# A change to a kernel

A Trainium2 kernel in raw Bass. Each change is traced through the code before it is run; then its result is given, and at the end why.

## The kernel

This version passes the check below. Parts that the changes do not touch are left out, as marked.

~~~python
from contextlib import ExitStack
import numpy as np
import concourse.bass as bass
from concourse import mybir
ALU = mybir.AluOpType
ACT = mybir.ActivationFunctionType
AX_X = mybir.AxisListType.X
F32 = mybir.dt.float32
F16 = mybir.dt.float16
BF16 = mybir.dt.bfloat16
I32 = mybir.dt.int32
U32 = mybir.dt.uint32
P = 128
def moe_gnn_program(nc, x, src, dst, edge_weight, gW1, gb1, gW2, gb2, geps, goffset, gscale,
                    Wr, br, ln_g, ln_b, W1, b1, W2, b2, out):
    N, D = x.shape
    E = src.shape[0]
    NE, _, H = W1.shape
    KC, HC = D // P, H // P
    NT = (N + P - 1) // P
    LAST = N - (NT - 1) * P
    NB = NT
    U = 8
# ... lines 24 to 28 left out
    S0 = (C0 + extra + U - 1) // U * U
    C1 = EC - C0
    S1 = (C1 + extra + U - 1) // U * U
    assert C1 == S0 and S1 <= 256
# ... lines 33 to 45 stand in the diff
    with ExitStack() as ctx:
        def sb(name, shape, dt):
            return ctx.enter_context(nc.sbuf_tensor(name, shape, dt))
        def sem(name):
            return ctx.enter_context(nc.semaphore(name))
        bank = [ctx.enter_context(nc.psum_tensor(f"bank{i}", [P, 512], F32)) for i in range(8)]
        Wall = sb("Wall", [P, 2 * NE * WE], F16)
        RA = sb("RA", [P, NT * D], F32)
        RB = sb("RB", [P, NT * D], F32)
        gbuf = sb("gbuf", [P, U, D], F32)
        stage = sb("stage", [P, KC * H], F32)
        W2BASE = NE * WE
        def f32view(t, at, n):
            return t[:, 2 * at:2 * (at + n)].bitcast(F32)
# ... lines 60 to 71 stand in the diff
        e_cum = Wall[:, NBC:2 * NBC]
        e_pos = Wall[:, 2 * NBC:4 * NBC].bitcast(F32)
        PAY = 5
        epay = RB[:, 0:EC * PAY].rearrange("p (c k) -> p c k", k=PAY)
        e16 = RB[:, 0:EC * PAY].bitcast(F16).rearrange("p (c k two) -> p c k two", k=PAY, two=2)
        eb16 = RB[:, 0:EC * PAY].bitcast(BF16).rearrange("p (c k two) -> p c k two", k=PAY, two=2)
        nwords, wwords = e16[:, :, 2, :], eb16[:, :, 3, :]
        at = EC * PAY
        SR = U
        lo_hot = RB[:, at:at + SR * P // 2].bitcast(F16).rearrange("p (s n) -> p s n", s=SR)
        at += SR * P // 2
        lo_node = RB[:, at:at + SR * P].rearrange("p (s n) -> p s n", s=SR)
        at += SR * P
        lo_wt = RB[:, at:at + SR * P].rearrange("p (s n) -> p s n", s=SR)
        at += SR * P
        lo_rest = RB[:, at:at + SR * P // 2].bitcast(BF16).rearrange("p (s n) -> p s n", s=SR)
        at += SR * P // 2
        hi16 = RB[:, at:at + SR * SMAX // 2].bitcast(F16).rearrange("p (s n) -> p s n", s=SR)
        at += SR * SMAX // 2
        assert at <= NT * D
        rec_i, rec_f = [], []
        at = w2f + 2 * NT * D
        for c in range(2):
            rec_i.append(f32view(Wall, at, SLOTS[c]).bitcast(I32))
# ... lines 96 to 102 stand in the diff
        xhi, xlo, hhi, hlo, h32, ysb = [], [], [], [], [], []
        for q in range(2):
            for lst, n in ((xhi, D // 2), (xlo, D // 2), (hhi, H // 2), (hlo, H // 2)):
                lst.append(RA[:, at:at + n].bitcast(F16))
                at += n
            h32.append(RA[:, at:at + H])
            at += H
# ... lines 110 to 119 stand in the diff
        upto = sb("upto", [32, 32], F32)
        iota_i = RA[:, 0:256].bitcast(I32)
        iota_f = sb("iota_f", [P, P], F32)
        iota_h = sb("iota_h", [P, 256], F16)
        tile_at = sb("tile_at", [P, NT], F32)
        part_i = sb("part_i", [P, 1], F32)
        zero_h = sb("zero_h", [P, 256], F16)
        one_h = sb("one_h", [P, 1], F16)
        one_b = sb("one_b", [3, P], BF16)
        Sw = sb("Sw", [P, 4, P], F32)
        pay_slot = sb("pay_slot", [P, 2, HALF, PAY], F32)
        idx_slot = sb("idx_slot", [P, U], I32)
        rec_slot = sb("rec_slot", [P, 2, HALF, 2], F32)
        blk_tab = [sb(f"blk_tab{c}", [1, SLOTS[c] // HALF], I32) for c in range(2)]
        exp_tab = sb("exp_tab", [1, FT], I32)
        biasT = sb("biasT", [P, P], F32)
        b1T = sb("b1T", [P, NE * HC], F32)
        b2raw = gbuf[0:3, :, :].rearrange("p a d -> p (a d)")
        b2rows = stage[0:3, 0:NE * D // 2].bitcast(BF16)
        eps1 = sb("eps1", [P, 1], F32)
        Wr_sb = sb("Wr_sb", [P, KC, NE], F32)
        br_bc = sb("br_bc", [P, NE], F32)
# ... lines 142 to 147 stand in the diff
        at = NT * 6
        cnt, cprev, first = (small[:, at + 32 * k:at + 32 * (k + 1)] for k in range(3))
        at += 96
# ... lines 151 to 153 left out
        blk_row = stage[0:1, 1600:1600 + SMAX]
        assert at + P <= 4 * P
        pos_u = sb("pos_u", [P, RC], I32)
        gate = sb("gate", [P, 2, NT], F32)
        rows_in = stage[:, 0:P]
        ei = [stage[:, (k + 1) * 400:(k + 1) * 400 + EC].bitcast(I32) for k in range(3)]
# ... lines 160 to 167 left out
        lg = rslice(0, NT * NE).rearrange("p (t e) -> p t e", e=NE)
# ... lines 169 to 177 left out
        r_pos = stage[:, 512:512 + NE * RC]
        pos_f = stage[:, 1024:1024 + RC]
        bwork = stage[0:3, NE * D // 2:NE * D]
        edges_in = sem("edges_in")
        x_loaded = sem("x_loaded")
# ... lines 183 to 189 stand in the diff
        small_in = sem("small_in")
        const_done = sem("const_done")
        dve_step = sem("dve_step")
# ... lines 193 to 213 left out
        recs_taken = sem("recs_taken")
# ... lines 215 to 219 left out
        agg_mm = sem("agg_mm")
# ... lines 221 to 223 left out
        w_done = sem("w_done")
        b1_mm = sem("b1_mm")
        b1_free = sem("b1_free")
        mlp_in = sem("mlp_in")
        t_mm = sem("t_mm")
        t_out = sem("t_out")
        h1_mm = sem("h1_mm")
        h1_out = sem("h1_out")
        h2_mm = sem("h2_mm")
        h2_out = sem("h2_out")
# ... lines 234 to 240 stand in the diff
        lg_mm = sem("lg_mm")
        top_ready = sem("top_ready")
        exp_done = sem("exp_done")
# ... lines 244 to 264 left out
        def _(sp):
            pcols = EC_FULL
            rows = E // pcols
            rest = E - rows * pcols
            sp.wait_ge(const_done, 1)
            for a, t in ((src, e_src), (dst, e_dst), (edge_weight, ew)):
                sp.dma_start(t[0:rows, 0:pcols], a[0:rows * pcols].rearrange("(p c) -> p c", c=pcols)
                             ).then_inc(edges_in, 16)
                sp.dma_start(t[rows:rows + 1, 0:rest], a[rows * pcols:E].rearrange("(p c) -> p c", p=1)
# ... lines 274 to 279 left out
            sp.dma_start(rows_in[64:80, :], ln_g.rearrange("e (c p) -> (e c) p", p=P)).then_inc(small_in, 16)
            sp.dma_start(rows_in[80:96, :], ln_b.rearrange("e (c p) -> (e c) p", p=P)).then_inc(small_in, 16)
            sp.dma_start(rows_in[96:98, :], gb1.rearrange("(c p) -> c p", p=P)).then_inc(small_in, 16)
# ... lines 283 to 288 stand in the diff
            zrow = zero_h[:, :].bitcast(F32)
            for h in range(2):
                sp.dma_start(xs_d[:, h * P:(h + 1) * P].rearrange("(t p) d -> p t d", p=P),
                             zrow.rearrange("p (a d) -> p a d", a=1).to_broadcast([P, FT, P])).then_inc(xs_zeroed, 16)
            sp.wait_ge(recs_taken, 1)
# ... lines 294 to 296 left out
            with sp.Fori(0, NE) as e:
                sp.wait_ge(b1_mm, 2 * e + 2)
                sp.wait_ge(w_done, 2 * e + 2)
                sp.dma_start(stage[:, :].rearrange("p (a c h) -> p a c h", a=1, c=KC),
                             w1_v[:, bass.ds(e, 1), :, :]).then_inc(staged, 16)
            sp.wait_ge(b1_mm, 2 * NE + 2)
            with sp.Fori(0, PREP2) as e:
# ... lines 304 to 316 stand in the diff
            sp.dma_start(b2raw, b2.rearrange("e d -> (e d)").partition_broadcast(3)).then_inc(b2_in, 16)
            with sp.Fori(0, NE - PREP2) as e:
                sp.wait_ge(w_done, 2 + 2 * NE + 2 * PREP2 + 2 * e)
                sp.dma_start(stage[:, :].rearrange("p (a c d) -> p a c d", a=1, c=HC),
                             w2_v[:, bass.ds(e + PREP2, 1), :, :]).then_inc(staged, 16)
# ... lines 322 to 326 left out
            with sp.Fori(0, FT // XR - 1) as i:
# ... lines 328 to 337 left out
            for t in range(NT):
                n = P if t < NT - 1 else LAST
                sp.wait_ge(combined, 2 * (t + 1))
                sp.dma_start(out[t * P:t * P + n, :], x1[0:n, t, :]).then_inc(out_done, 16)
            sp.wait_ge(out_done, 16 * NT)
        @block.gpsimd
        def _(pool):
            steps = [0]
            def link(ins):
                steps[0] += 1
                ins.then_inc(pool_step, 1)
                pool.wait_ge(pool_step, steps[0])
# ... lines 350 to 352 left out
            pool.nop().then_inc(const_done, 1)
            link(pool.memset(x_in[:, NT - 1, :], 0.0))
            pool.nop().then_inc(const_done, 1)
# ... lines 356 to 375 left out
            pool.nop().then_inc(const_done, 1)
            pool.wait_ge(xl_stored, 32)
            def gathers(tiles, before):
                with pool.Fori(0, tiles // U) as i:
                    for j in range(U):
                        if j % 2 == 0:
                            pool.wait_ge(idx_ready, before // 2 + 4 * i + j // 2 + 1)
                        pool.wait_ge(agg_mm, before + U * i + j + 1)
                        pool.sem_inc(slot_claimed, 1)
                        pool.indirect_dma_start(
                            out=gbuf[:, j, :], out_offset=None, in_=xl_d,
                            in_offset=bass.IndirectOffsetOnAxis(ap=idx_slot[:, j:j + 1].bitcast(U32), axis=0),
                        ).then_inc(gathered[j], 16)
            gathers(S0, 0)
# ... lines 390 to 399 stand in the diff
                    n = P if t < NT - 1 else LAST
                    pool.indirect_dma_start(
                        out=xs_d, out_offset=bass.IndirectOffsetOnAxis(
                            ap=pos_u[0:n, k * NT + t:k * NT + t + 1].bitcast(U32), axis=0),
                        in_=xn[0:n, t, :], in_offset=None).then_inc(scattered, 16)
# ... lines 405 to 418 left out
        def _(pe):
            mm = nc.tensor.matmul
            pe.nop().then_inc(sort_mm, SR)
            pe.nop().then_inc(b1_mm, 2)
            pe.nop().then_inc(agg_mm, U)
            pe.nop().then_inc(ft_mm, 2)
            pe.nop().then_inc(up_mm, 4)
            pe.nop().then_inc(down_mm, 2)
            pe.wait_ge(const_done, 3)
            misc = bank[7]
            def prefixes(nth, B, S):
                pe.wait_ge(counts_ready, nth)
                mm(misc[:, 0:B], above[:, :], cnt[:, 0:B], start=True, stop=True)
                mm(misc[:, 32:32 + B], ones[:, :], cnt[:, 0:B], start=True, stop=True)
                mm(misc[0:B, 64:65], cnt[:, 0:B], ones[:, 0:1], start=True, stop=True).then_inc(counts_mm, 1)
                pe.wait_ge(room_ready, nth)
                mm(misc[0:B, 96:97], upto[0:B, 0:B], room_f[0:B, 32:33], start=True, stop=True).then_inc(ends_mm, 1)
                pe.wait_ge(past_ready, nth)
                mm(misc[0:1, 128:128 + S], one_h32[0:B, :], past[0:B, 0:S], start=True, stop=True).then_inc(table_mm, 1)
# ... lines 438 to 442 left out
            nc.tensor.transpose(misc[:, 0:P], rows_in, ident[:, :]).then_inc(bias_mm, 1)
# ... lines 444 to 454 left out
            def agg_step(g, gi, j):
# ... lines 456 to 458 left out
                mm(bank[5 + j % 2][:, 0:D], Sw[:, j % 4, :], gbuf[:, j, :], start=True, stop=True).then_inc(agg_mm, 1)
# ... lines 460 to 463 left out
            pe.wait_ge(recs_taken, 1)
# ... lines 465 to 469 left out
            with pe.Fori(0, NE) as e:
                for a in range(2):
                    for j in range(U):
                        agg_step(S0 + U * (2 * e + a) + j, 16 * (S0 // U + 2 * e + a + 1), j)
                    pe.wait_ge(staged, 16 * (e + 1))
                    pe.wait_ge(b1_free, 2 * e + a + 1)
                    for hc in range(HC // 2):
                        for kc in range(KC):
                            w = kc * H + (HC // 2 * a + hc) * P
                            m = mm(misc[:, hc:hc + 1], stage[:, w:w + P],
                                   biasT[:, bass.ds(80 + KC * e + kc, 1)], start=kc == 0, stop=kc == KC - 1)
                    m.then_inc(b1_mm, 1)
            with pe.Fori(2 * NE, S1 // U) as i:
# ... lines 483 to 526 stand in the diff
                pe.wait_ge(fx_split, t + 1)
                for kc in range(KC):
                    m = nc.tensor.transpose(bank[6 + q % 2][:, kc * P:kc * P + P], xs[q][:, kc * P:kc * P + P], ident[:, :])
                m.then_inc(ft_mm, 1)
            def expert(t):
                return pe.value_load(exp_tab[0:1, bass.ds(t, 1)], min_val=0, max_val=NE - 1)
            def up(t, q, ex):
                e = pe.snap(ex * WE)
                pe.wait_ge(fx_split, 2 + t + 1)
                for hb in range(2):
                    pe.wait_ge(gelu_done, 2 * t + hb + 1)
                    for hc in range(HC // 2 * hb, HC // 2 * (hb + 1)):
                        o = bank[2 * q + hb][:, (hc % 4) * P:(hc % 4) * P + P]
# ... lines 540 to 559 left out
            pe.wait_ge(w_done, 2 + 4 * NE)
# ... lines 561 to 579 left out
        def _(act):
            steps = [0]
            def link(ins):
                steps[0] += 1
# ... lines 584 to 593 stand in the diff
            with act.Fori(0, NT) as t:
                act.activation(xl[:, bass.ds(t, 1), :], x_in[:, bass.ds(t, 1), :], ACT.Identity,
                               bias=nmr[:, bass.ds(t, 1)], scale=rstd[:, bass.ds(t, 1)]).then_inc(xl_done, 1)
                act.wait_ge(xl_done, t + 1)
                act.activation(acc[:, bass.ds(t, 1), :], xl[:, bass.ds(t, 1), :], ACT.Copy,
                               scale=eps1[:, 0:1]).then_inc(acc_set, 1)
            act.wait_ge(bias_mm, 1)
            act.activation(biasT[:, :], bank[7][:, 0:P], ACT.Copy).then_inc(bias_mm, 1)
            def pay(col, h):
                act.activation(pay_slot[:, h, :, :].rearrange("p c k -> p (c k)"),
                               epay.rearrange("p c k -> p (c k)")[:, bass.ds(col * PAY, HALF * PAY)], ACT.Copy).then_inc(pay_ready, 1)
            def idx(c, col, j):
                act.activation(idx_slot[:, j:j + 2], rec_i[c][:, bass.ds(col, 2)], ACT.Copy).then_inc(idx_ready, 1)
            def rec(c, col, h):
                act.activation(rec_slot[:, h, :, :].rearrange("p c k -> p (c k)"),
                               rec_f[c].rearrange("p c k -> p (c k)")[:, bass.ds(col * 2, HALF * 2)], ACT.Copy).then_inc(rec_ready, 1)
# ... lines 610 to 620 left out
            def words(col, s, rest):
# ... lines 622 to 626 left out
                act.activation(lo_wt[:, s, :], lo_hot[:, s, :], ACT.Copy, scale=pay_slot[:, h, jj, 3:4]).then_inc(words_built, 1)
# ... lines 628 to 644 left out
            act.wait_ge(recs_taken, 1)
# ... lines 646 to 662 left out
            act.wait_ge(recs_taken, 2)
            for j in range(0, U, 2):
                act.wait_ge(gathered[j], 16 * (S0 // U))
                act.wait_ge(gathered[j + 1], 16 * (S0 // U))
                idx(1, j, j)
            for h in range(2):
                act.wait_ge(sw_built, S0 - U + HALF * (h + 1))
                rec(1, HALF * h, h)
            def w1_high(m):
                act.wait_ge(staged, 16 * (m // 2 + 1))
                act.activation(Wall[:, bass.ds((m // 2) * WE + (m % 2) * H, H)], stage[:, bass.ds((m % 2) * H, H)], ACT.Copy,
                               scale=biasT[:, bass.ds(64 + m, 1)]).then_inc(w_hi, 1)
            def w2_high(m):
                act.wait_ge(staged, 16 * (NE + m // 2 + 1))
                act.activation(Wall[:, bass.ds(W2BASE + (m // 2) * WE + (m % 2) * H, H)], stage[:, bass.ds((m % 2) * H, H)],
                               ACT.Copy, scale=WSCALE).then_inc(w_hi, 1)
            def rec_loop(it0, n, work, shift):
                with act.Fori(it0, it0 + n) as i:
                    for h in range(2):
                        for j in range(HALF * h, HALF * (h + 1), 2):
                            idx_next(1, U * i, 16 * (S0 // U + i + 1), j)
                        rec_next(1, S0 + U * i + HALF * h, U * i + HALF * h, h)
                    if work:
                        work(i - shift)
# ... lines 687 to 724 stand in the diff
                act.wait_ge(ft_mm, 2 + t + 1)
                act.wait_ge(up_mm, 2 * t + 2)
                act.activation(xhi[q], bank[6 + q][:, 0:D], ACT.Copy).then_inc(fx_hi, 1)
            def gelu(t, q):
                e = act.snap(act.value_load(exp_tab[0:1, bass.ds(t, 1)], min_val=0, max_val=NE - 1) * HC)
                act.wait_ge(h_split, t + 1)
                for hb in range(2):
                    act.wait_ge(up_mm, 4 + 2 * t + hb + 1)
                    for hc in range(HC // 2 * hb, HC // 2 * (hb + 1)):
                        m = act.activation(h32[q][:, hc * P:hc * P + P], bank[2 * q + hb][:, (hc % 4) * P:(hc % 4) * P + P],
                                           ACT.Gelu, bias=b1T[:, bass.ds(e + hc, 1)], scale=1.0 / WSCALE)
# ... lines 736 to 745 left out
        def _(dve):
            steps = [0]
            def link(ins):
                steps[0] += 1
                ins.then_inc(dve_step, 1)
                dve.wait_ge(dve_step, steps[0])
            dve.nop().then_inc(agg_added, 2)
            dve.nop().then_inc(b1_free, 1)
            dve.nop().then_inc(fx_split, 2)
            dve.nop().then_inc(h_split, 2)
            dve.nop().then_inc(y_out, 2)
            dve.nop().then_inc(y_stored[0], 16)
            dve.nop().then_inc(y_stored[1], 16)
            dve.nop().then_inc(w_done, 2)
# ... lines 760 to 773 left out
            def place(nth, B, T, oh, cum, work, S, pos, table, misc=bank[7]):
# ... lines 775 to 780 left out
                dve.nop().then_inc(counts_ready, 1)
                dve.wait_ge(counts_mm, nth)
# ... lines 783 to 791 left out
                dve.nop().then_inc(room_ready, 1)
# ... lines 793 to 797 left out
                dve.wait_ge(ends_mm, nth)
                link(dve.tensor_scalar(ends[0:B, :], misc[0:B, 96:97], 1.0 / P, None, ALU.mult))
                link(dve.tensor_scalar(past[0:B, 0:S], iota_h[0:B, 0:S], ends[0:B, 0:1], None, ALU.is_ge))
                dve.nop().then_inc(past_ready, 1)
                dve.wait_ge(table_mm, nth)
                link(dve.tensor_scalar(table, misc[0:1, 128:128 + S], float(B - 1), None, ALU.min))
                return table
            def edge_places(c):
# ... lines 806 to 809 left out
                link(dve.tensor_tensor(oh, blk_h[:, c0:c0 + T].rearrange("p (a t) -> p a t", a=1).to_broadcast([P, NB, T]),
                                       iota_h[:, 0:NB].rearrange("p (b a) -> p b a", a=1).to_broadcast([P, NB, T]), ALU.is_equal))
                place(c + 1, NB, T, oh, cum, work, SLOTS[c], pos_j[:, 0:T].bitcast(F32), blk_row[:, 0:SLOTS[c]])
                four = blk_row[:, 0:SLOTS[c]].rearrange("p (g k) -> p g k", k=HALF)
                for k in range(HALF - 2, 0, -1):
                    link(dve.scalar_tensor_tensor(out=four[:, :, k], in0=four[:, :, k + 1], scalar=float(NB),
                                                  in1=four[:, :, k], op0=ALU.mult, op1=ALU.add))
                link(dve.scalar_tensor_tensor(out=blk_tab[c][:, :], in0=four[:, :, 1], scalar=float(NB),
                                              in1=four[:, :, 0], op0=ALU.mult, op1=ALU.add))
                link(dve.tensor_copy(pos_i[:, 0:T], pos_j[:, 0:T].bitcast(F32)))
                link(dve.tensor_scalar(pos_j[:, 0:T], pos_i[:, 0:T], P - 1, None, ALU.bitwise_and))
                link(dve.tensor_copy(epay[:, c0:c0 + T, 0], pos_j[:, 0:T]))
# ... lines 822 to 852 stand in the diff
                dve.wait_ge(sort_mm, c + 1)
                p_ = [pay_slot[:, h, jj, k:k + 1] for k in range(PAY)]
                dve.tensor_scalar(lo_hot[:, s, :], iota_h[:, 0:P], p_[0], None, ALU.is_equal).then_inc(hot_built, 1)
                if rest:
                    dve.tensor_scalar(lo_rest[:, s, :], iota_h[:, 0:P], p_[0], p_[4], ALU.is_equal, ALU.mult)
                dve.tensor_scalar(hi16[:, s, 0:S], iota_h[:, 0:S], p_[1], None, ALU.is_equal).then_inc(sort_built, 1)
            def records(c):
# ... lines 860 to 863 left out
                link(dve.tensor_scalar(odd, bank[1][:, 0:S], float(P), None, ALU.is_ge))
                link(dve.scalar_tensor_tensor(out=twice, in0=bank[0][:, 0:S], scalar=2.0, in1=odd, op0=ALU.mult, op1=ALU.add))
                link(dve.tensor_scalar(rec_i[c], twice, -2.0, 0.0, ALU.add, ALU.max))
                link(dve.scalar_tensor_tensor(out=rec_f[c][:, :, 0], in0=odd, scalar=-float(P), in1=bank[1][:, 0:S],
                                              op0=ALU.mult, op1=ALU.add))
# ... lines 869 to 874 stand in the diff
                    if j % HALF == 0:
                        dve.wait_ge(pay_ready, 2 * i + j // HALF + 1)
                    sort_build(U * i + j, j // HALF, j % HALF, j % SR, S0, True)
            dve.wait_ge(pay_ready, C0 // HALF + 1)
            for j in range(HALF):
                sort_build(C0 + j, 0, j, j, S1, False)
            records(0)
            dve.wait_ge(acc_set, NT)
            def sw_build(g, j):
                dve.wait_ge(agg_mm, g + 5)
                r = rec_slot[:, j // HALF, j % HALF, :]
                dve.tensor_scalar(Sw[:, j % 4, :], iota_f[:, 0:P], r[:, 0:1], r[:, 1:2], ALU.is_equal, ALU.mult).then_inc(sw_built, 1)
# ... lines 887 to 889 left out
            def agg_add(g, b, j):
                dve.wait_ge(agg_mm, U + g + 1)
                dve.wait_ge(agg_added, 2 + g)
                a = RA[:, bass.ds(b * D, D)]
                dve.tensor_tensor(a, a, bank[5 + j % 2][:, 0:D], ALU.add).then_inc(agg_added, 1)
# ... lines 895 to 917 left out
            def w1_low(m):
                dve.wait_ge(w_hi, m + 1)
                at = (m // 2) * WE + (m % 2) * H
                dve.scalar_tensor_tensor(out=Wall[:, bass.ds(at + KC * H, H)],
                                         in0=stage[:, bass.ds((m % 2) * H, H)], scalar=biasT[:, bass.ds(64 + m, 1)],
                                         in1=Wall[:, bass.ds(at, H)], op0=ALU.mult, op1=ALU.subtract).then_inc(w_done, 1)
                dve.wait_ge(b1_mm, 2 + m + 1)
                dve.tensor_tensor(b1T[:, bass.ds(m * (HC // 2), HC // 2)], biasT[:, bass.ds(m * (HC // 2), HC // 2)],
                                  bank[7][:, 0:HC // 2], ALU.add).then_inc(b1_free, 1)
            def w2_low(m):
                dve.wait_ge(w_hi, 2 * NE + m + 1)
                at = W2BASE + (m // 2) * WE + (m % 2) * H
                dve.scalar_tensor_tensor(out=Wall[:, bass.ds(at + 2 * H, H)], in0=stage[:, bass.ds((m % 2) * H, H)],
                                         scalar=WSCALE, in1=Wall[:, bass.ds(at, H)],
                                         op0=ALU.mult, op1=ALU.subtract).then_inc(w_done, 1)
            dve.wait_ge(bias_mm, 2)
            link(dve.tensor_scalar(biasT[:, 64:80], biasT[:, 64:80], WSCALE, None, ALU.mult))
            dve.nop().then_inc(g_scaled, 1)
            def agg_loop(it0, n, work, shift):
                with dve.Fori(it0, it0 + n) as i:
                    agg_steps(i, S0, 1, False, False)
                    if work:
                        work(i - shift)
# ... lines 941 to 983 stand in the diff
                link(dve.tensor_tensor(eq, lg, bc_e(topv[:, k, :]), ALU.is_lt))
                link(dve.scalar_tensor_tensor(out=cand, in0=eq, scalar=float(NE), in1=e_row, op0=ALU.mult, op1=ALU.add))
                link(dve.tensor_reduce(topi[:, k, :], cand, AX_X, ALU.min))
                link(dve.tensor_tensor(eq, e_row, bc_e(topi[:, k, :]), ALU.is_equal))
                if k == 0:
                    link(dve.scalar_tensor_tensor(out=lg, in0=eq, scalar=-3.0e38, in1=lg, op0=ALU.mult, op1=ALU.add))
                link(dve.tensor_tensor(oh[:, :, k * NT:(k + 1) * NT].rearrange("p b t -> p t b"), eq, bc_e(r_ok), ALU.mult))
            link(dve.tensor_tensor(r_e, topv[:, 1, :], topv[:, 0, :], ALU.subtract))
            dve.nop().then_inc(top_ready, 1)
# ... lines 993 to 995 left out
            dve.nop().then_inc(pos_ready, 1)
# ... lines 997 to 1000 left out
            dve.nop().then_inc(router_done, 1)
# ... lines 1002 to 1004 left out
            dve.wait_ge(w_done, 2 + 4 * NE)
# ... lines 1006 to 1019 left out
            dve.nop().then_inc(b2_ready, 1)
            dve.wait_ge(scattered, 16 * RC)
            def x_low(t, q):
                dve.wait_ge(fx_hi, t + 1)
                dve.wait_ge(up_mm, 2 * t + 2)
                dve.tensor_tensor(xlo[q], bank[6 + q][:, 0:D], xhi[q], ALU.subtract).then_inc(fx_split, 1)
            def h_parts(t, q):
# ... lines 1027 to 1030 left out
                dve.tensor_tensor(hlo[q], h32[q], hhi[q], ALU.subtract).then_inc(h_split, 1)
            def y_rows(t, q, n):
                dve.wait_ge(down_mm, 2 + t + 1)
                dve.wait_ge(y_stored[q], 16 * (n + 1))
                dve.tensor_scalar(ysb[q], bank[4 + q][:, 0:D], 1.0 / WSCALE, None, ALU.mult).then_inc(y_out, 1)
# ... lines 1036 to 1046 left out
            for t in range(NT):
                n = P if t < NT - 1 else LAST
                for k in range(KTOP):
# ... lines 1050 to 1053 left out
                    dve.scalar_tensor_tensor(out=x1[0:n, t, :], in0=gbuf[0:n, g % U, :], scalar=gate[0:n, k, t:t + 1],
                                             in1=x1[0:n, t, :], op0=ALU.mult, op1=ALU.add).then_inc(combined, 1)
# ... lines 1056 to 1070 left out
~~~

## The check

Each version is built for the chip and then run in the instruction-level simulator with its race detector on. The run must end, and the outputs must be finite and agree with the reference within bounds. A version can fail by a data race, a semaphore race, a deadlock, NaN or inf, wrong values, a read of memory that it has not written, or a refusal by the build. The simulator fills memory that was never written with NaN and refuses most reads of bytes that still belong to an earlier tile. The race detector takes semaphore waits and drains, with what follows from them, as order. Queue order serves between TensorE's matmuls and transposes, except in the row-tile case below; on another engine it does not order a compute instruction's write after an earlier compute instruction's read, whatever the distance. It also counts as data races, when nothing orders them, two engines on one PSUM bank and 32-partition quadrant, reads included; two matmuls from different row tiles of one tiling mode into one bank and quadrant; and two Pool instructions in which different Q7 cores both read or both write the same 16 partitions, the cores being counted from each operand's start partition. A wait on an engine's compute instruction covers its earlier compute instructions. Most reads of SBUF or PSUM bytes last written under another tensor's name are refused, padding included.

## Change 1, to the kernel above

~~~diff
--- before.py
+++ after.py
@@ -33,13 +33,16 @@
     COLS, SLOTS, CSTART = (C0, C1), (S0, S1), (0, C0)
     CMAX, SMAX = max(COLS), max(SLOTS)
     KTOP = 2
+    LN_EPS, GNN_EPS = 1e-5, 1e-10
     RC = KTOP * NT
     FT = (N * KTOP + NE * (P - 1)) // P
     FT += -FT % 4
     WSCALE = 32.0
     WE = 2 * KC * H
     assert WE == 2 * HC * D
-    PREP2 = NE // 2
+    PREP2 = (S1 // U - 1 - 2 * NE) // 2
+    G = 5
+    assert NT % G == 0 and 0 < PREP2 < NE
     xl_d = nc.dram_tensor("xl_d", (N, D), F32, kind="Internal").ap()
     xs_d = nc.dram_tensor("xs_d", (FT * P, D), F32, kind="Internal").ap()
     ys_d = nc.dram_tensor("ys_d", (FT * P, D), F32, kind="Internal").ap()
@@ -60,12 +63,8 @@
         w2f = W2BASE // 2
         x_in = f32view(Wall, w2f, NT * D).rearrange("p (t d) -> p t d", d=D)
         xl = f32view(Wall, w2f + NT * D, NT * D).rearrange("p (t d) -> p t d", d=D)
-        late = w2f + PREP2 * WE // 2
-        h1T = f32view(Wall, late, NT * D).rearrange("p (c n) -> p c n", c=KC)
-        xl2 = f32view(Wall, late, NT * D).rearrange("p (t d) -> p t d", d=D)
         acc = RA[:, :].rearrange("p (t d) -> p t d", d=D)
         h2, xn = acc, acc
-        aggT = RB[:, :].rearrange("p (c n) -> p c n", c=KC)
         x1 = RB[:, :].rearrange("p (t d) -> p t d", d=D)
         NBC = NB * CMAX
         e_oh = Wall[:, 0:NBC]
@@ -96,7 +95,12 @@
             at += SLOTS[c]
             rec_f.append(f32view(Wall, at, 2 * SLOTS[c]).rearrange("p (c k) -> p c k", k=2))
             at += 2 * SLOTS[c]
-        assert at <= NE * WE
+        assert w2f + PREP2 * WE // 2 <= w2f + 2 * NT * D
+        gw1 = f32view(Wall, at, KC * D).rearrange("p (c n) -> p c n", c=KC)
+        gw2 = f32view(Wall, at + KC * D, KC * D).rearrange("p (c n) -> p c n", c=KC)
+        at += 2 * KC * D
+        gb2_bc, gsc_bc, gof_bc = (f32view(Wall, at + k * D, D) for k in range(3))
+        assert at + 3 * D <= NE * WE
         XR = 4
         xs = [RA[:, q * D:(q + 1) * D] for q in range(XR)]
         at = XR * D
@@ -110,10 +114,7 @@
             ysb.append(RA[:, at:at + D])
             at += D
         assert at <= NT * D
-        gw1 = gbuf[:, 0:2, :]
-        gw2 = gbuf[:, 2:4, :]
-        gb2_bc, gsc_bc, gof_bc = gbuf[:, 4, :], gbuf[:, 5, :], gbuf[:, 6, :]
-        xT = [stage[:, q * D:(q + 1) * D] for q in range(2)]
+        aggT, h1T, xT = ([stage[:, (2 * k + q) * D:(2 * k + q + 1) * D] for q in range(2)] for k in range(3))
         ident = sb("ident", [P, P], F32)
         ones = sb("ones", [P, P], F32)
         above = sb("above", [P, P], F32)
@@ -142,6 +143,7 @@
         lnt = sb("lnt", [P, 4, NT], F32)
         rstd = sb("rstd", [P, NT], F32)
         nmr = sb("nmr", [P, NT], F32)
+        mean1 = sb("mean1", [P, NT], F32)
         ends = sb("ends", [P, 1], F32)
         small = Sw[:, :, :].rearrange("p s n -> p (s n)")
         stats = small[:, 0:NT * 6].rearrange("p (t s) -> p t s", s=6)
@@ -183,7 +185,6 @@
         stats_done = sem("stats_done")
         var_ready = sem("var_ready")
         root_done = sem("root_done")
-        scaled = sem("scaled")
         x1_done = sem("x1_done")
         hhi_done = sem("hhi_done")
         g_scaled = sem("g_scaled")
@@ -234,7 +235,8 @@
         h2_relu = sem("h2_relu")
         x_again = sem("x_again")
         x_shift = sem("x_shift")
-        ln_coef = sem("ln_coef")
+        centred = sem("centred")
+        xn_coef = sem("xn_coef")
         norm_out = sem("norm_out")
         r_mm = sem("r_mm")
         r_out = sem("r_out")
@@ -283,6 +285,11 @@
             sp.dma_start(eps1[:, :], geps.partition_broadcast(P)).then_inc(small_in, 16)
             sp.dma_start(Wr_sb[:, :, :], Wr.rearrange("(c p) e -> p c e", p=P)).then_inc(small_in, 16)
             sp.dma_start(br_bc[:, :], br.partition_broadcast(P)).then_inc(small_in, 16)
+            sp.dma_start(gw1, gW1.rearrange("(c p) n -> p c n", p=P)).then_inc(mlp_in, 16)
+            sp.dma_start(gw2, gW2.rearrange("(c p) n -> p c n", p=P)).then_inc(mlp_in, 16)
+            sp.dma_start(gb2_bc, gb2.partition_broadcast(P)).then_inc(mlp_in, 16)
+            sp.dma_start(gsc_bc, gscale.partition_broadcast(P)).then_inc(mlp_in, 16)
+            sp.dma_start(gof_bc, goffset.partition_broadcast(P)).then_inc(mlp_in, 16)
             sp.wait_ge(xl_done, NT)
             sp.dma_start(xl_d[0:FULL, :].rearrange("(t p) d -> p t d", p=P), xl[:, 0:NT - 1, :]).then_inc(xl_stored, 16)
             sp.dma_start(xl_d[FULL:N, :], xl[0:LAST, NT - 1, :]).then_inc(xl_stored, 16)
@@ -304,13 +311,7 @@
                 sp.wait_ge(w_done, 2 + 2 * NE + 2 * e)
                 sp.dma_start(stage[:, :].rearrange("p (a c d) -> p a c d", a=1, c=HC),
                              w2_v[:, bass.ds(e, 1), :, :]).then_inc(staged, 16)
-            sp.wait_ge(agg_mm, U + S0 + S1)
-            sp.dma_start(gw1, gW1.rearrange("(c p) n -> p c n", p=P)).then_inc(mlp_in, 16)
-            sp.dma_start(gw2, gW2.rearrange("(c p) n -> p c n", p=P)).then_inc(mlp_in, 16)
-            sp.dma_start(gb2_bc, gb2.partition_broadcast(P)).then_inc(mlp_in, 16)
-            sp.dma_start(gsc_bc, gscale.partition_broadcast(P)).then_inc(mlp_in, 16)
-            sp.dma_start(gof_bc, goffset.partition_broadcast(P)).then_inc(mlp_in, 16)
-            sp.wait_ge(h1_out, 8 * KC)
+            sp.wait_ge(recs_taken, 2)
             sp.dma_start(x1[:, 0:NT - 1, :], x[0:FULL, :].rearrange("(t p) d -> p t d", p=P)).then_inc(x_again, 16)
             sp.dma_start(x1[0:LAST, NT - 1, :], x[FULL:N, :]).then_inc(x_again, 16)
             sp.wait_ge(router_done, 1)
@@ -390,10 +391,12 @@
             gathers(S1, S0)
             pool.wait_ge(x_again, 32)
             pool.wait_ge(mlp_in, 80)
-            pool.tensor_tensor(x1, x1, gof_bc.rearrange("p (a d) -> p a d", a=1).to_broadcast([P, NT, D]),
-                               ALU.add).then_inc(x_shift, 1)
+            for g in range(NT // G):
+                rows = x1[:, G * g:G * (g + 1), :]
+                pool.tensor_tensor(rows, rows, gof_bc.rearrange("p (a d) -> p a d", a=1).to_broadcast([P, G, D]),
+                                   ALU.add).then_inc(x_shift, 1)
             pool.wait_ge(pos_ready, 1)
-            pool.wait_ge(norm_out, 3 * NT)
+            pool.wait_ge(norm_out, NT)
             pool.wait_ge(xs_zeroed, 32)
             for k in range(KTOP):
                 for t in range(NT):
@@ -483,44 +486,49 @@
                 for j in range(U):
                     agg_step(S0 + U * i + j, 16 * (S0 // U + i + 1), j)
             pe.wait_ge(agg_added, 2 + S0 + S1)
-            for t in range(NT):
-                if t >= 4:
-                    pe.wait_ge(t_out, t - 3)
-                for kc in range(KC):
-                    m = nc.tensor.transpose(bank[t % 4][:, kc * P:kc * P + P], acc[:, t, kc * P:kc * P + P], ident[:, :])
-                m.then_inc(t_mm, 1)
             pe.wait_ge(mlp_in, 80)
-            NBK = NT * P // 8
-            for nb in range(8):
-                pe.wait_ge(t_out, min(NT, -(-(nb + 1) * NBK // P)))
-                for oc in range(KC):
-                    b = bank[4 + (nb * KC + oc) % 4]
-                    if nb * KC + oc >= 4:
-                        pe.wait_ge(h1_out, nb * KC + oc - 3)
+            for n in range(-2, NT + 2 * G + 1):
+                t = n + 2
+                if 0 <= t < NT:
+                    if t >= 2:
+                        pe.wait_ge(t_out, t - 1)
                     for kc in range(KC):
-                        m = mm(b[:, 0:NBK], gw1[:, kc, oc * P:oc * P + P], aggT[:, kc, nb * NBK:(nb + 1) * NBK],
+                        m = nc.tensor.transpose(bank[t % 2][:, kc * P:kc * P + P], acc[:, t, kc * P:kc * P + P], ident[:, :])
+                    m.then_inc(t_mm, 1)
+                t = n + 1
+                if 0 <= t < NT:
+                    pe.wait_ge(t_out, t + 1)
+                    if t >= 2:
+                        pe.wait_ge(h1_out, KC * (t - 1))
+                    for oc in range(KC):
+                        for kc in range(KC):
+                            m = mm(bank[2 + t % 2][:, oc * P:oc * P + P], gw1[:, kc, oc * P:oc * P + P],
+                                   aggT[t % 2][:, kc * P:kc * P + P], start=kc == 0, stop=kc == KC - 1)
+                    m.then_inc(h1_mm, 1)
+                t = n
+                if 0 <= t < NT:
+                    pe.wait_ge(h1_out, KC * (t + 1))
+                    if t >= 1:
+                        pe.wait_ge(h2_out, t)
+                    for kc in range(KC):
+                        m = mm(bank[4][:, 0:D], h1T[t % 2][:, kc * P:kc * P + P], gw2[:, kc, :],
                                start=kc == 0, stop=kc == KC - 1)
-                    m.then_inc(h1_mm, 1)
-            for t in range(NT):
-                pe.wait_ge(h1_out, min(8, -(-(t + 1) * P // NBK)) * KC)
-                if t >= 4:
-                    pe.wait_ge(h2_out, t - 3)
-                for kc in range(KC):
-                    m = mm(bank[t % 4][:, 0:D], h1T[:, kc, t * P:t * P + P], gw2[:, kc, :],
-                           start=kc == 0, stop=kc == KC - 1)
-                m.then_inc(h2_mm, 1)
-            for t in range(NT):
-                pe.wait_ge(norm_out, NT + t + 1)
-                if t >= 2:
-                    pe.wait_ge(r_out, t - 1)
-                for kc in range(KC):
-                    m = nc.tensor.transpose(bank[4 + t % 2][:, kc * P:kc * P + P], xl2[:, t, kc * P:kc * P + P], ident[:, :])
-                m.then_inc(r_mm, 1)
-                pe.wait_ge(r_out, t + 1)
-                for kc in range(KC):
-                    m = mm(bank[6][:, t * NE:(t + 1) * NE], xT[t % 2][:, kc * P:kc * P + P], Wr_sb[:, kc, :],
-                           start=kc == 0, stop=kc == KC - 1)
-                m.then_inc(lg_mm, 1)
+                    m.then_inc(h2_mm, 1)
+                t = n - 2 * G
+                if 0 <= t < NT:
+                    pe.wait_ge(norm_out, t + 1)
+                    if t >= 2:
+                        pe.wait_ge(r_out, t - 1)
+                    for kc in range(KC):
+                        m = nc.tensor.transpose(bank[5 + t % 2][:, kc * P:kc * P + P], xn[:, t, kc * P:kc * P + P], ident[:, :])
+                    m.then_inc(r_mm, 1)
+                t = n - 2 * G - 1
+                if 0 <= t < NT:
+                    pe.wait_ge(r_out, t + 1)
+                    for kc in range(KC):
+                        m = mm(misc[:, t * NE:(t + 1) * NE], xT[t % 2][:, kc * P:kc * P + P], Wr_sb[:, kc, :],
+                               start=kc == 0, stop=kc == KC - 1)
+                    m.then_inc(lg_mm, 1)
             prefixes(3, NE, FT)
             def turn(t, q, n):
                 pe.wait_ge(xs_in[q], 16 * n)
@@ -584,10 +592,10 @@
                 ins.then_inc(act_step, 1)
                 act.wait_ge(act_step, steps[0])
             act.nop().then_inc(gelu_done, 4)
-            def root(nth):
+            def root(nth, lo, hi):
                 act.wait_ge(var_ready, nth)
-                act.activation(rstd[:, :], lnt[:, 2, :], ACT.Sqrt).then_inc(root_done, 1)
-            root(1)
+                act.activation(rstd[:, lo:hi], lnt[:, 2, lo:hi], ACT.Sqrt).then_inc(root_done, 1)
+            root(1, 0, NT)
             act.wait_ge(xl_scaled, 1)
             act.wait_ge(small_in, 112)
             link(act.activation(eps1[:, :], eps1[:, :], ACT.Copy, bias=1.0))
@@ -687,38 +695,47 @@
             act.wait_ge(g_scaled, 1)
             rec_loop(0, 2 * NE, w1_high, 0)
             rec_loop(2 * NE, 2 * PREP2, w2_high, 2 * NE)
-            rec_loop(2 * (NE + PREP2), S1 // U - 1 - 2 * (NE + PREP2), None, 0)
-            for t in range(NT):
-                act.wait_ge(t_mm, t + 1)
-                act.activation(aggT[:, :, t * P:(t + 1) * P],
-                               bank[t % 4][:, 0:D].rearrange("p (c n) -> p c n", c=KC), ACT.Copy).then_inc(t_out, 1)
-            NBK = NT * P // 8
-            for nb in range(8):
-                for oc in range(KC):
-                    n = nb * KC + oc
-                    act.wait_ge(h1_mm, n + 1)
-                    act.activation(h1T[:, oc, nb * NBK:(nb + 1) * NBK], bank[4 + n % 4][:, 0:NBK], ACT.Relu,
-                                   bias=biasT[:, 96 + oc:97 + oc]).then_inc(h1_out, 1)
-            with act.Fori(0, NT) as t:
-                act.wait_ge(h2_out, t + 1)
-                act.activation(h2[:, bass.ds(t, 1), :], h2[:, bass.ds(t, 1), :], ACT.Relu).then_inc(h2_relu, 1)
-            def normalise(nth, to, of):
-                root(1 + nth)
-                act.wait_ge(ln_coef, nth)
-                with act.Fori(0, NT) as t:
-                    act.activation(to[:, bass.ds(t, 1), :], of[:, bass.ds(t, 1), :], ACT.Identity,
-                                   bias=nmr[:, bass.ds(t, 1)], scale=rstd[:, bass.ds(t, 1)]).then_inc(norm_out, 1)
-            normalise(1, h2, h2)
-            normalise(2, xl2, x1)
-            for t in range(NT):
-                act.wait_ge(r_mm, t + 1)
-                if t >= 2:
-                    act.wait_ge(lg_mm, t - 1)
-                act.activation(xT[t % 2], bank[4 + t % 2][:, 0:D], ACT.Copy).then_inc(r_out, 1)
-            normalise(3, xn, xl2)
+            if S1 // U - 1 > 2 * (NE + PREP2):
+                rec_loop(2 * (NE + PREP2), S1 // U - 1 - 2 * (NE + PREP2), None, 0)
+            act.wait_ge(w_done, 2 + 2 * (NE + PREP2))
+            for n in range(-2, NT + 2 * G + 1):
+                t = n + 2
+                if 0 <= t < NT:
+                    act.wait_ge(t_mm, t + 1)
+                    if t >= 2:
+                        act.wait_ge(h1_mm, t - 1)
+                    act.activation(aggT[t % 2], bank[t % 2][:, 0:D], ACT.Copy).then_inc(t_out, 1)
+                t = n + 1
+                if 0 <= t < NT:
+                    act.wait_ge(h1_mm, t + 1)
+                    if t >= 2:
+                        act.wait_ge(h2_mm, t - 1)
+                    for oc in range(KC):
+                        act.activation(h1T[t % 2][:, oc * P:oc * P + P], bank[2 + t % 2][:, oc * P:oc * P + P], ACT.Relu,
+                                       bias=biasT[:, 96 + oc:97 + oc]).then_inc(h1_out, 1)
+                t = n
+                if t > 0 and t % G == 0 and t <= NT + G:
+                    g = t // G - 1
+                    root(2 + g, G * max(g - 1, 0), min(G * (g + 1), NT))
+                if 0 <= t < NT:
+                    act.wait_ge(h2_out, t + 1)
+                    act.activation(h2[:, t, :], h2[:, t, :], ACT.Relu).then_inc(h2_relu, 1)
+                t = n - 2 * G
+                if 0 <= t < NT:
+                    act.wait_ge(xn_coef, t // G + 1)
+                    act.activation(xn[:, t, :], x1[:, t, :], ACT.Identity, bias=nmr[:, t:t + 1],
+                                   scale=rstd[:, t:t + 1]).then_inc(norm_out, 1)
+                t = n - 2 * G - 1
+                if 0 <= t < NT:
+                    act.wait_ge(r_mm, t + 1)
+                    if t >= 2:
+                        act.wait_ge(lg_mm, t - 1)
+                    act.activation(xT[t % 2], bank[5 + t % 2][:, 0:D], ACT.Copy).then_inc(r_out, 1)
+            act.wait_ge(var_ready, 3 + NT // G)
+            act.activation(lnt[:, 1, :], lnt[:, 3, :], ACT.Sqrt).then_inc(root_done, 1)
             act.wait_ge(top_ready, 1)
             act.activation(gate[:, 1, :], r_e, ACT.Exp).then_inc(exp_done, 1)
-            act.wait_ge(norm_out, 3 * NT)
+            act.wait_ge(x1_done, NT)
             with act.Fori(2 * PREP2, 2 * NE) as m:
                 w2_high(m)
             def x_high(t, q):
@@ -822,31 +839,34 @@
                 link(dve.tensor_scalar(pos_j[:, 0:T], pos_i[:, 0:T], 7, None, ALU.arith_shift_right))
                 link(dve.tensor_copy(epay[:, c0:c0 + T, 1], pos_j[:, 0:T]))
                 dve.nop().then_inc(payload_set, 1)
-            lns = [0]
-            def coefficients(eps):
-                m0, v0, m1, v1 = (stats[:, :, k] for k in (1, 2, 4, 5))
-                mean, dev, var = lnt[:, 0, :], lnt[:, 1, :], lnt[:, 2, :]
+            def moments(lo, hi):
+                m0, v0, m1, v1 = (stats[:, lo:hi, k] for k in (1, 2, 4, 5))
+                mean, dev, var = (lnt[:, k, lo:hi] for k in range(3))
                 link(dve.tensor_tensor(mean, m0, m1, ALU.add))
                 link(dve.tensor_tensor(dev, m0, m1, ALU.subtract))
                 link(dve.tensor_tensor(var, v0, v1, ALU.add))
                 link(dve.scalar_tensor_tensor(out=dev, in0=dev, scalar=0.25, in1=dev, op0=ALU.mult, op1=ALU.mult))
                 link(dve.scalar_tensor_tensor(out=var, in0=var, scalar=1.0 / D, in1=dev, op0=ALU.mult, op1=ALU.add))
-                link(dve.tensor_scalar(var, var, eps, None, ALU.add))
-                dve.nop().then_inc(var_ready, 1)
-                lns[0] += 1
-                dve.wait_ge(root_done, lns[0])
-                link(dve.reciprocal(rstd[:, :], rstd[:, :]))
-                link(dve.tensor_tensor(dev, rstd[:, :], rstd[:, :], ALU.mult))
-                link(dve.scalar_tensor_tensor(out=dev, in0=dev, scalar=-0.5, in1=var, op0=ALU.mult, op1=ALU.mult))
-                link(dve.scalar_tensor_tensor(out=rstd[:, :], in0=dev, scalar=1.5, in1=rstd[:, :], op0=ALU.add, op1=ALU.mult))
-                link(dve.scalar_tensor_tensor(out=nmr[:, :], in0=mean, scalar=-0.5, in1=rstd[:, :], op0=ALU.mult, op1=ALU.mult))
+            def refine(r_, v_, tmp):
+                link(dve.reciprocal(r_, r_))
+                link(dve.tensor_tensor(tmp, r_, r_, ALU.mult))
+                link(dve.scalar_tensor_tensor(out=tmp, in0=tmp, scalar=-0.5, in1=v_, op0=ALU.mult, op1=ALU.mult))
+                link(dve.scalar_tensor_tensor(out=r_, in0=tmp, scalar=1.5, in1=r_, op0=ALU.add, op1=ALU.mult))
+            def coefficients(nth, lo, hi):
+                dve.wait_ge(root_done, nth)
+                refine(rstd[:, lo:hi], lnt[:, 2, lo:hi], lnt[:, 1, lo:hi])
+                link(dve.scalar_tensor_tensor(out=nmr[:, lo:hi], in0=lnt[:, 0, lo:hi], scalar=-0.5, in1=rstd[:, lo:hi],
+                                              op0=ALU.mult, op1=ALU.mult))
             edge_places(0)
             dve.wait_ge(x_loaded, 32)
             with dve.Fori(0, NT) as t:
                 dve.bn_stats(stats[:, bass.ds(t, 1), :].rearrange("p a s -> p (a s)"),
                              x_in[:, bass.ds(t, 1), :].rearrange("p a d -> p (a d)")).then_inc(stats_done, 1)
             dve.wait_ge(stats_done, NT)
-            coefficients(1e-5)
+            moments(0, NT)
+            link(dve.tensor_scalar(lnt[:, 2, :], lnt[:, 2, :], LN_EPS, None, ALU.add))
+            dve.nop().then_inc(var_ready, 1)
+            coefficients(1, 0, NT)
             dve.nop().then_inc(xl_scaled, 1)
             edge_places(1)
             def sort_build(c, h, jj, s, S, rest):
@@ -869,6 +889,8 @@
                 link(dve.tensor_copy(odd, bank[4][:, 0:S]))
                 link(dve.tensor_tensor(odd, odd, bank[3][:, 0:S], ALU.add))
                 link(dve.tensor_tensor(rec_f[c][:, :, 1], odd, bank[2][:, 0:S], ALU.add))
+                if c:
+                    link(dve.memset(x1[:, NT - 1, :], 0.0))
                 dve.nop().then_inc(recs_taken, 1)
             with dve.Fori(0, C0 // U) as i:
                 for j in range(U):
@@ -941,43 +963,64 @@
             first_built(S0)
             agg_loop(0, 2 * NE, w1_low, 0)
             agg_loop(2 * NE, 2 * PREP2, w2_low, 2 * NE)
-            agg_loop(2 * (NE + PREP2), S1 // U - 1 - 2 * (NE + PREP2), None, 0)
+            if S1 // U - 1 > 2 * (NE + PREP2):
+                agg_loop(2 * (NE + PREP2), S1 // U - 1 - 2 * (NE + PREP2), None, 0)
             agg_steps(S1 // U - 1, S0, 1, False, True)
             dve.wait_ge(mlp_in, 80)
-            for t in range(NT):
-                dve.wait_ge(h2_mm, t + 1)
-                dve.tensor_tensor(h2[:, t, :], bank[t % 4][:, 0:D], gb2_bc, ALU.add).then_inc(h2_out, 1)
-            nstat = [NT]
-            def statistics(rows, ready, base):
-                with dve.Fori(0, NT) as t:
-                    dve.wait_ge(ready, base + t + 1)
-                    dve.bn_stats(stats[:, bass.ds(t, 1), :].rearrange("p a s -> p (a s)"),
-                                 rows[:, bass.ds(t, 1), :].rearrange("p a d -> p (a d)")).then_inc(stats_done, 1)
-                nstat[0] += NT
-                dve.wait_ge(stats_done, nstat[0])
-            statistics(h2, h2_relu, 0)
-            coefficients(1e-10)
-            dve.nop().then_inc(ln_coef, 1)
-            dve.wait_ge(x_shift, 1)
-            with dve.Fori(0, NT) as t:
-                dve.wait_ge(norm_out, t + 1)
-                a = h2[:, bass.ds(t, 1), :].rearrange("p a d -> p (a d)")
-                b = x1[:, bass.ds(t, 1), :].rearrange("p a d -> p (a d)")
-                dve.tensor_tensor(a, a, gsc_bc, ALU.mult).then_inc(scaled, 1)
-                dve.wait_ge(scaled, t + 1)
-                dve.tensor_tensor(b, b, a, ALU.add).then_inc(x1_done, 1)
-            statistics(x1, x1_done, 0)
-            coefficients(1e-5)
-            dve.nop().then_inc(ln_coef, 1)
-            statistics(xl2, norm_out, NT)
-            coefficients(1e-5)
-            dve.nop().then_inc(ln_coef, 1)
+            nstat = NT
+            def row_stats(rows, t):
+                dve.bn_stats(stats[:, t, :], rows[:, t, :]).then_inc(stats_done, 1)
+            for n in range(NT + G + 1):
+                u = n - G
+                if n < NT:
+                    dve.wait_ge(h2_mm, n + 1)
+                    dve.tensor_tensor(h2[:, n, :], bank[4][:, 0:D], gb2_bc, ALU.add).then_inc(h2_out, 1)
+                if n > 0 and n % G == 0:
+                    g = n // G - 1
+                    coefficients(2 + g, G * max(g - 1, 0), min(G * (g + 1), NT))
+                    if g:
+                        dve.nop().then_inc(xn_coef, 1)
+                if 0 <= u < NT:
+                    dve.scalar_tensor_tensor(out=h2[:, u, :], in0=h2[:, u, :], scalar=mean1[:, u:u + 1], in1=gsc_bc,
+                                             op0=ALU.subtract, op1=ALU.mult).then_inc(centred, 1)
+                if n < NT:
+                    dve.wait_ge(h2_relu, n + 1)
+                    row_stats(h2, n)
+                    nstat += 1
+                if 0 <= u < NT:
+                    dve.wait_ge(centred, u + 1)
+                    dve.wait_ge(x_shift, u // G + 1)
+                    dve.scalar_tensor_tensor(out=x1[:, u, :], in0=h2[:, u, :], scalar=rstd[:, u:u + 1], in1=x1[:, u, :],
+                                             op0=ALU.mult, op1=ALU.add).then_inc(x1_done, 1)
+                    dve.wait_ge(x1_done, u + 1)
+                    row_stats(x1, u)
+                    nstat += 1
+                if n % G == G - 1:
+                    g = n // G
+                    dve.wait_ge(stats_done, nstat)
+                    moments(G * max(g - 1, 0), min(G * (g + 1), NT))
+                    if g < NT // G:
+                        w = slice(G * g, G * (g + 1))
+                        link(dve.tensor_scalar(mean1[:, w], lnt[:, 0, w], 0.5, None, ALU.mult))
+                        link(dve.tensor_scalar(lnt[:, 2, w], lnt[:, 2, w], GNN_EPS, None, ALU.add))
+                    if g:
+                        w = slice(G * (g - 1), G * g)
+                        v_, u_ = lnt[:, 2, w], lnt[:, 3, w]
+                        link(dve.tensor_scalar(u_, v_, LN_EPS, None, ALU.add))
+                        link(dve.scalar_tensor_tensor(out=v_, in0=u_, scalar=LN_EPS, in1=v_, op0=ALU.mult, op1=ALU.add))
+                        link(dve.reciprocal(u_, u_))
+                        link(dve.tensor_tensor(u_, u_, v_, ALU.mult))
+                    dve.nop().then_inc(var_ready, 1)
+            dve.nop().then_inc(var_ready, 1)
+            dve.wait_ge(root_done, 3 + NT // G)
+            refine(lnt[:, 1, :], lnt[:, 3, :], lnt[:, 2, :])
+            link(dve.tensor_tensor(lnt[:, 1, :], lnt[:, 1, :], lnt[:, 3, :], ALU.mult))
             dve.wait_ge(lg_mm, NT)
             bc_e = lambda a: a.rearrange("p (t a) -> p t a", a=1).to_broadcast([P, NT, NE])
             e_row = iota_f[:, 0:NE].rearrange("p (a e) -> p a e", a=1).to_broadcast([P, NT, NE])
             oh = r_oh.rearrange("p (b t) -> p b t", b=NE)
-            link(dve.tensor_tensor(lg, bank[6][:, 0:NT * NE].rearrange("p (t e) -> p t e", e=NE),
-                                   br_bc[:, :].rearrange("p (a e) -> p a e", a=1).to_broadcast([P, NT, NE]), ALU.add))
+            link(dve.tensor_tensor(lg, bank[7][:, 0:NT * NE].rearrange("p (t e) -> p t e", e=NE), bc_e(lnt[:, 1, :]), ALU.mult))
+            link(dve.tensor_tensor(lg, lg, br_bc[:, :].rearrange("p (a e) -> p a e", a=1).to_broadcast([P, NT, NE]), ALU.add))
             link(dve.tensor_scalar(r_ok, tile_at[:, 0:NT], part_i[:, 0:1], float(N), ALU.add, ALU.is_lt))
             for k in range(KTOP):
                 link(dve.tensor_reduce(topv[:, k, :], lg, AX_X, ALU.max))
~~~

### Trace

1. Hunks in order.
 - Constants: `PREP2` becomes `(S1 // U - 1 - 2 * NE) // 2`; `G = 5`; an assert.
 - `aggT` leaves RB; full-size `h1T` and `xl2` go.
 - `gw1, gw2, gb2_bc, gsc_bc, gof_bc` move from gbuf to Wall behind the records.
 - `aggT, h1T, xT` become two-slot buffers in stage.
 - `mean1` added; semaphores `scaled`, `ln_coef` swapped for `centred`, `xn_coef`.
 - SP: MLP weights load early; x1 reload waits `recs_taken` 2.
 - Pool: x_shift split into NT/G adds; scatter waits `norm_out` NT.
 - PE: one software pipeline over banks 0–7.
 - ACT: matching pipeline, ranged `root`, final Sqrt.
 - DVE: `moments`, `refine`, `coefficients` split; memset of the last x1 tile; pipelined loop; logits rescaled from bank 7.

2. `rows_in` rows 64:80 for LN gains and 96:98 for gb1 give NE=8, KC=2, so D=256; `b1T` and rows 0:64 fit HC=8, H=1024, WE=4096. The RA carve needs 1024+2·2560=6144 ≤ NT·256, so NT≥24, and the old Wall assert limits NT to about 29; with NT%5==0, NT=25. The old `rec_loop` length needed S1/U−1>24 or thereabouts. For S1=224, PREP2=(27−16)//2=5 and one trip remains. EC's exact value is in left-out lines, so the new asserts are consistent for plausible values, though not proved.

3. Does the new Wall region fit? Units of fp32: w2f=16384, +12800=29184, records at most 3·256·2=1536 → 30720, +1024 → 31744, +768=32512 ≤ 32768. It fits at the largest slot count. Prepared W2 for PREP2=5 ends at w2f+10240, below the records. SBUF growth is mean1, 100 bytes per partition.

4. Who else touches those weights? SP writes them once, five DMAs, `mlp_in` 80, awaited by PE, Pool and DVE. `e_pos` ends at f16 element 4·NBC, about 20000 for C0 near 200, below W2BASE. The late `w2_high` over experts PREP2..7 overwrites them after `act.wait_ge(x1_done, NT)`. x1_done NT implies h2_mm NT (PE done with gw1 and gw2), all `centred` (gsc_bc), all h2_out (gb2_bc) and all x_shift (gof_bc). Closed.

5. Is RB free when SP waits `recs_taken` 2? `records(1)` reads the sort banks after the sort matmuls, so the lo_* and hi16 readers are finished; the exact chunk-1 lines are left out. The printed DVE side consumes every `pay` before its build. The memset of x1's last tile is linked before the nop, and SP's DMA of LAST rows follows `recs_taken`, so the overlap is ordered. Pool then waits `x_again` 32.

6. Is stage free for aggT (0:512), h1T (512:1024), xT (1024:1536)? ACT waits `w_done` 2+2(NE+PREP2); `w2_low` raises it once per m, so every prepared half has been read. SP's next staging lies behind `router_done`, which comes after lg_mm NT. r_pos and pos_f overlap h1T and xT, but belong to routing after lg_mm. rslice is left out; lg is written after `lg_mm, NT`.

7. PE/ACT slots, t=2: PE waits t_out 1 (bank 0 drained of t=0), ACT waits h1_mm 1 (aggT[0] read). h1 for t=2 waits h1_out 2, both oc evacuations of t=0. ACT's h1T[0] waits h2_mm 1. h2 for t waits h2_out t, freeing bank 4. Banks 5/6 wait r_out t−1; xT waits lg_mm t−1. At t=24 the waits are 23, 23, 46, 23, 24, 23 and 23, all producible. Initial use of banks 0–6 follows `agg_added` 2+S0+S1, raised by DVE after records. Bank 7's b1 reads by DVE precede its h2_out. Each logits group closes before the next start, in other columns (200 in all), so cleared bits do no harm, by the Trainium skill's PSUM page.

8. Can the pipeline deadlock? At n=5 ACT runs root(2), needing var_ready 2 from DVE at n=4, which needs h2_relu 5 from ACT at n=4. DVE at n=5 waits h2_mm 6; PE makes it from h1_out 12, which ACT gave at n=4. ACT's root precedes its wait for h2_out 6; DVE's h2 add precedes its wait for root_done 2. At n=10 PE does h2 for t=10 before norm_out 1; ACT does root(3), waits h2_out 11, relus, then waits xn_coef 1, which DVE raises at n=10 before waiting h2_relu 11. At n=11 PE transposes xn[1] and then waits r_out 1, which ACT reaches since r_mm 1 is done.
 The last counts: moments at n=4..29 raise var_ready to 7; ACT roots at n=5..30 wait 2..7; the final nop gives 8 = 3+NT/G, and root_done ends at 8. ACT and PE run to n=35, where t=n−11=24. No cycle.

9. Do rstd, nmr and stats survive their reuse? At n=10 coefficients cover groups 0 and 1: group 0 now holds x1's terms, group 1 h2's. DVE reads rstd for u=5..9 during n=10..14. Root at n=15 overwrites groups 1 and 2 only after var_ready 4, preceded by `stats_done, nstat` that includes those x1 rows. ACT's xn for t=0..4 reads group 0, not written again. stats row 0 is rewritten at n=5, after linked moments consumed it at n=4. mean1 slices are written once each.

10. Same-engine write-after-read: `centred` rewrites h2[u] five trips after bn_stats read it, with `stats_done` waited at the group end. ACT's xn overwrites h2[t] after xn_coef, which follows x1_done. The in-place h2 pair waits `centred`, then `x1_done`. On ACT, the aggT and h1T reuse waits cover reads by PE. The final ACT write of lnt row 1 follows the last linked coefficients; row 3 is complete from the per-group writes, and row 2 is free as scratch.

11. Arithmetic. With variance v and e=1e-5, the second LN then third LN gives (x1−m)/sqrt(v/(v+e)+e)/sqrt(v+e) = (x1−m)/sqrt(v+e(v+e)). The code makes u_=v+e, v_=e·u_+v: equal. Logits of the middle LN are xn·Wr·sqrt(v_/u_), and `refine` of sqrt(lnt3) times lnt3 is that root. GraphNorm: mean1=0.5·(m0+m1), then (h2−mean)·gsc·rstd+x+gof: equal, with eps 1e-10. A zero variance yields v_≥1e-10, so the reciprocals remain finite; the padded x1 rows are zeroed first.

12. Operand legality: Pool adds are SBUF only, all starting at partition 0, so each Q7 core keeps its own partitions. The logits multiply takes one PSUM input and one SBUF broadcast. The two SBUF inputs of each DVE op start in quadrant 0. Scatter waits norm_out NT, the full xn, and combine writes x1 behind `scattered`.

13. Forecast: no fault found. The riskiest new access is the early x1 DMA into RB, closed by `sp.wait_ge(recs_taken, 2)`; the residual doubt is the left-out sort lines and the drawn-size assert.

Verdict before the run: it passes the check (chance of passing: 83 in 100).

### Result

The version passed the check.

## Why change 1 passed

A near version read memory that it had not written, or went out of bounds:

~~~text
RuntimeError: Attempt to read data for sbuf tensor RB (id: 8) accessed memory that's partially uninitialized
~~~

From that version to this one:

~~~diff
--- before.py
+++ after.py
@@ -890,4 +890,6 @@
                 link(dve.tensor_tensor(odd, odd, bank[3][:, 0:S], ALU.add))
                 link(dve.tensor_tensor(rec_f[c][:, :, 1], odd, bank[2][:, 0:S], ALU.add))
+                if c:
+                    link(dve.memset(x1[:, NT - 1, :], 0.0))
                 dve.nop().then_inc(recs_taken, 1)
             with dve.Fori(0, C0 // U) as i:
~~~

The easiest break is in tile `NT - 1` of `x1`. SP fills only `x1[0:LAST, NT - 1, :]`, while Pool's last `pool.tensor_tensor(rows, rows, ...)` covers all 128 partitions of `x1[:, G * g:G * (g + 1), :]`.

Earlier, `aggT = RB[:, :]` was written in full by ACT before x returned, which initialised those rows under RB's name. The change moves `aggT` to `stage`, so that cover disappears. The sort carve does not replace it: with `EC` at most 400 (from the 400 spacing of `ei`) and `SMAX` at most 256 it ends by element 2000+3072+1024 = 6096, below the last tile's start at 24·256 = 6144, taking the inferred NT=25 and D=256.

`link(dve.memset(x1[:, NT - 1, :], 0.0))` now writes them. It is waited for before the second `recs_taken`, which SP awaits before its DMAs, and Pool awaits `x_again` 32.

The near version lacks just this memset, and its message calls RB "partially uninitialized". The message names no instruction; the likely reader is that Pool add. The deciding rule, that never-written bytes must as a rule not be read, comes from the check and the message.

On a chip. No chip run of this version is shown, and a pass in the simulator leaves that open.

The trace in hindsight. The deciding step is 5, with step 11's "the padded x1 rows are zeroed first": they place the memset before SP's DMA and see the padding zeroed. They treat it as ordering and finite arithmetic, and never say that moving `aggT` out of RB removed the only full write of the last tile; step 13 names the early x1 DMA instead. Step 2 rests on inferred sizes, step 5 on left-out sort lines and step 6 on a left-out `rslice`. The pass settles those doubts for the simulated run: the asserts hold, and the early DMA into RB and the reuse of stage raise no fault.

To carry over. When a change moves a buffer that used to fill a whole tensor, check whether a later partial load, such as the last tile's `LAST` rows, relied on that fill for rows which a full-height instruction still reads.
